# A change to a kernel

A Trainium2 kernel in raw Bass. Each change is traced through the code before it is run; then its result is given, and at the end why.

## The inputs

From the reference program:

~~~python
kernel_name = 'mk_macaron_d1_jaxref_r4_429858'
_drawn_inputs = setup_inputs
def setup_inputs(seed: int=0):
    np.random.seed(seed)
    _w = jnp.asarray
    def _L0_attn_setup():
        import jax, jax.numpy as jnp
        import numpy as np
        def _sin_rpe(Lq, d_model, dtype):
            inv_freq = 1.0 / 10000.0 ** (jnp.arange(0, d_model, 2, dtype=jnp.float32) / d_model)
            pos = jnp.arange(-(Lq - 1), Lq, dtype=jnp.float32)
            ang = pos[:, None] * inv_freq[None, :]
            emb = jnp.zeros((2 * Lq - 1, d_model), dtype=jnp.float32)
            emb = emb.at[:, 0::2].set(jnp.sin(ang)).at[:, 1::2].set(jnp.cos(ang))
            return emb.astype(dtype)
        def _rel_shift(x):
            B, H, Lq, Lr = x.shape
            xp = jnp.concatenate([jnp.zeros((B, H, Lq, 1), x.dtype), x], axis=-1)
            xp = xp.reshape(B, H, Lr + 1, Lq)
            return xp[:, :, 1:].reshape(B, H, Lq, Lr)[..., Lr - Lq:]
        key = jax.random.key(seed)
        ks = jax.random.split(key, 7)
        B, Lq, D, H = (1, 512, 256, 16)
        d_head = D // H
        s = 0.02
        return {'w': jax.random.normal(ks[0], (B, Lq, D), jnp.float32), 'Wq': jax.random.normal(ks[1], (D, D), jnp.float32) * s, 'Wk': jax.random.normal(ks[2], (D, D), jnp.float32) * s, 'Wv': jax.random.normal(ks[3], (D, D), jnp.float32) * s, 'Wr': jax.random.normal(ks[4], (D, D), jnp.float32) * s, 'u_bias': jax.random.normal(ks[5], (H, d_head), jnp.float32) * 0.02, 'v_bias': jax.random.normal(ks[6], (H, d_head), jnp.float32) * 0.02}
    _L0_attn_in = _L0_attn_setup()
    def _L0_ffn_setup():
        import jax, jax.numpy as jnp
        import numpy as np
        TOP_K = 2
        key = jax.random.key(seed)
        k1, k2, k3, k4 = jax.random.split(key, 4)
        B_, S, D = (4, 2048, 256)
        E, R = (8, 16)
        x = jax.random.normal(k1, (B_, S, D), dtype=jnp.float32)
        Wg = jax.random.normal(k2, (D, E), dtype=jnp.float32) * 0.02
        A = jax.random.normal(k3, (E, D, R), dtype=jnp.float32) * 0.02
        Bm = jax.random.normal(k4, (E, R, D), dtype=jnp.float32) * 0.02
        return {'x': x, 'Wg': Wg, 'A': A, 'B': Bm}
    _L0_ffn_in = _L0_ffn_setup()
    _d = {'L0_attn_w': _L0_attn_in['w'], 'L0_attn_Wq': _L0_attn_in['Wq'], 'L0_attn_Wk': _L0_attn_in['Wk'], 'L0_attn_Wv': _L0_attn_in['Wv'], 'L0_attn_Wr': _L0_attn_in['Wr'], 'L0_attn_u_bias': _L0_attn_in['u_bias'], 'L0_attn_v_bias': _L0_attn_in['v_bias'], 'L0_ffn_Wg': _L0_ffn_in['Wg'], 'L0_ffn_A': _L0_ffn_in['A'], 'L0_ffn_B': _L0_ffn_in['B']}
    _x0 = _d['L0_attn_w']
    _d['L0_attn_w'] = jax.random.normal(jax.random.fold_in(jax.random.key(seed), 1), (2, 2048, 256), dtype=_x0.dtype)
    del _x0
    return _d
def setup_inputs(seed=0):
    import zlib
    import numpy as np
    out = dict(_drawn_inputs(seed))
    spreads = {}
    factors = {'L0_attn_Wq': 8.0,
     'L0_attn_Wk': 8.0,
     'L0_attn_Wv': 7.583,
     'L0_attn_Wr': 8.0,
     'L0_attn_u_bias': 8.0,
     'L0_attn_v_bias': 8.0,
     'L0_ffn_Wg': 3.617,
     'L0_ffn_A': 3.114,
     'L0_ffn_B': 3.123}
    for name, (base, spread) in spreads.items():
        noise = np.random.default_rng([zlib.crc32(name.encode()), seed]).standard_normal(out[name].shape)
        drawn = base * np.exp(spread * noise) if base else spread * noise
        out[name] = jnp.asarray(drawn.astype(out[name].dtype))
    for name, factor in factors.items():
        out[name] = (out[name] * factor).astype(out[name].dtype)
    return out
~~~

## The kernel

This version passes the check below. Parts that the changes do not touch are left out, as marked.

~~~python
from contextlib import ExitStack
import concourse.bass as bass
from concourse import mybir
ALU = mybir.AluOpType
ACT = mybir.ActivationFunctionType
AX = mybir.AxisListType
F32 = mybir.dt.float32
BF16 = mybir.dt.bfloat16
U32 = mybir.dt.uint32
P = 128
Q_PARTS = (0, 0, 0, 1, 1, 2)
K_PARTS = (0, 1, 2, 0, 1, 0)
EPS = 1e-5
def build_program(nc, x, wq_t, wk_t, wv_t, wr_t, u_bias, v_bias, w_in, w_out, pos_t, ident, fold, iota, out):
    NB, L, D = x.shape
    E = iota.shape[2]
    ER = w_out.shape[0]
    R = ER // E
    H, DH = 16, D // 16
    KT = D // P
    NI = L // P
    NPOS = 2 * L
    WIN = L + P
    TG = 4
    GT = TG * P
    GB = L // GT
    NG = NB * GB
    HEADS = NB * H
    STACK = len(Q_PARTS) * DH
    VW = 32
    SCALE = float(DH) ** -0.5
    NEG = -3.0e38
    BANK = 512
    assert (P, D, DH, KT, ER) == (128, 256, 16, 2, 128)
    ctx = ExitStack()
    with ctx:
        def sb(name, shape, dt=F32):
            return ctx.enter_context(nc.sbuf_tensor(name, shape, dt))
        def sem(name):
            return ctx.enter_context(nc.semaphore(name))
        def banks(c, tag):
            return [c.enter_context(nc.psum_tensor(f"bank{i}_{tag}", [P, BANK], F32)) for i in range(8)]
        qu_parts = nc.dram_tensor("qu_parts", (3, HEADS * DH, L), BF16, kind="Internal").ap()
        qv_parts = nc.dram_tensor("qv_parts", (3, HEADS * DH, L), BF16, kind="Internal").ap()
        k_parts = nc.dram_tensor("k_parts", (3, HEADS * DH, L), BF16, kind="Internal").ap()
        pos_parts = nc.dram_tensor("pos_parts", (3, H * DH, NPOS), BF16, kind="Internal").ap()
        v_heads = nc.dram_tensor("v_heads", (HEADS, P, NI * VW), F32, kind="Internal").ap()
        x_one = nc.dram_tensor("x_one", (NB, L, D), F32, kind="Internal").ap()
        attended = nc.dram_tensor("attended", (HEADS, P, NI * DH), F32, kind="Internal").ap()
# ... lines 50 to 53 left out
        def token_tiles(ap):
            return ap.rearrange("b (n p) d -> p (b n) d", p=P)
        def by_head(ap):
            return ap.rearrange("p (h d) -> p h d", h=H)
        NORM_STEPS = 2 * TG + 1
        FFN_STEPS = NORM_STEPS + 3 * TG + 7
        LANES = 2
        NPAIR = GB // LANES
        def in_step(*lanes):
            while lanes:
                lanes = [lane for lane in lanes if next(lane, "ended") != "ended"]
        def ffn_buffers(c, bank, tag, lane):
            def s(name, shape, dt=F32):
                return c.enter_context(nc.sbuf_tensor(f"{name}_{tag}", shape, dt))
            return dict(
                bank=bank[4 * lane:4 * lane + 4],
                norm=s("normed", [P, TG, D]), norm_t=s("normed_t", [P, KT, GT]),
                stats=s("stats", [P, TG, 6]), mean_var=s("mean_var", [P, TG, 2]), rstd=s("rstd", [P, TG]),
                var=s("var", [P, TG]), root=s("root", [P, TG]),
                logits=s("logits", [P, TG, E]), top=s("top", [P, TG, 8]), top_i=s("top_i", [P, TG, 8], U32),
                top_f=s("top_f", [P, TG, 2]), diff=s("diff", [P, TG]), ex=s("ex", [P, TG]),
                den=s("den", [P, TG]), w=s("w_top", [P, 2, TG]), mask=s("mask", [P, 2, TG, E]),
                gate=s("gate", [P, TG, E]), hw=s("hw", [P, TG, ER]), hw_t=s("hw_t", [P, GT]))
        def ffn_sems(tag):
            names = ("var", "rooted", "normed", "norm_tp", "norm_t", "hidden", "diff", "exp", "gated", "gated_tp", "gated_t",
                     "ffn", "chain", "y")
            return {n: sem(f"{n}_{tag}") for n in names}
        def wait_apart(eng, semaphore, count):
            eng.wait_ge(semaphore, count)
            eng.nop(nofuse=True)
# ... lines 84 to 101 left out
        def pairs(one_bank, width):
            return one_bank[:, 0:2 * width].rearrange("p (t c) -> p t c", t=2)
        def root(act, B, S, no):
            act.wait_ge(S["var"], no)
            act.activation(B["root"][:, :], B["var"][:, :], ACT.Sqrt).then_inc(S["rooted"], 1)
# ... lines 107 to 178 left out
        def transpose_normed(pe, B, transposed):
            for kt in range(KT):
                for t in range(TG):
                    last = pe.matmul(B["bank"][kt][:, t * P:(t + 1) * P], lhsT=B["norm"][:, t, kt * P:(kt + 1) * P],
                                     rhs=ident_sb[:, :], is_transpose=True, start=True, stop=True)
                last.then_inc(transposed, 1)
# ... lines 185 to 207 left out
        with ExitStack() as c1:
            def s1(name, shape, dt=F32):
                return c1.enter_context(nc.sbuf_tensor(name, shape, dt))
# ... lines 211 to 215 left out
            NPJ = 2 * KT
            NSPLIT = 3 * KT
            NPC = NPOS // BANK
            NSTEP = NORM_STEPS + FFN_STEPS
            bank = banks(c1, "one")
            LB, LS = [], []
            for lane in range(LANES):
                tag = f"one{lane}"
                LB.append(dict(ffn_buffers(c1, bank, tag, lane), x_one=s1(f"x_one_sb{lane}", [P, TG, D]),
                               v=s1(f"v_sb{lane}", [P, H, TG, VW]), proj=s1(f"proj{lane}", [P, NPJ, BANK]),
                               part=s1(f"part{lane}", [P, NSPLIT, 3, BANK], BF16),
                               rest=s1(f"rest{lane}", [P, NSPLIT, BANK])))
                names = ("normed2", "norm2_tp", "norm2_t", "projected", "proj_out", "v_projected", "v_out",
# ... lines 229 to 236 left out
            def _(sp):
                def load_pos(c):
                    sp.dma_start(pos_sb[:, c % 2],
                                 pos_t[:, c * BANK:(c + 1) * BANK].rearrange("(k p) n -> p k n", p=P))\
                        .then_inc(pos_loaded[c % 2], 16)
                sp.dma_start(wr_sb[:, :, :], wr_t.rearrange("(k p) n -> p k n", p=P)).then_inc(w_loaded, 16)
                load_pos(0)
                load_pos(1)
                for dst, src in ((w_in_sb, w_in), (wq_sb, wq_t), (wk_sb, wk_t), (wv_sb, wv_t)):
                    sp.dma_start(dst[:, :, :], src.rearrange("(k p) n -> p k n", p=P)).then_inc(w_loaded, 16)
                for dst, src in ((w_out_sb, w_out), (ident_sb, ident), (fold_sb, fold), (iota_sb, iota)):
                    sp.dma_start(dst.ap(), src).then_inc(w_loaded, 16)
                with nc.allow_non_contiguous_dma(reason="512 biases"):
                    for i, b in enumerate((u_bias, v_bias)):
                        sp.dma_start(bias_sb[:, i, :], b.rearrange("(k p) -> p k", p=P)).then_inc(w_loaded, 16)
                for b in range(NB):
                    sp.dma_start(x_all[:, b * NI:(b + 1) * NI, :], x[b].rearrange("(n p) d -> p n d", p=P))\
                      .then_inc(x_loaded, 16)
                for S in LS:
                    for s in S["stored"] + [S["v_stored"], S["x_one_stored"]]:
                        sp.sem_inc(s, 16)
                for c in range(NPC):
                    for m, (B, S) in enumerate(zip(LB, LS)):
                        sp.wait_ge(S["part3"], c + 1)
                        sp.dma_start(pos_parts[:, m * P:(m + 1) * P,
                                               c * BANK:(c + 1) * BANK].rearrange("s r n -> r s n"),
                                     B["part"][:, 0]).then_inc(S["stored"][0], 16)
                    if c + 2 < NPC:
                        for S in LS:
                            sp.wait_ge(S["projected"], c + 1)
                        load_pos(c + 2)
                def stores(lane, b, q, n):
                    B, S = LB[lane], LS[lane]
                    sp.wait_ge(S["y"], (n + 1) * TG)
                    sp.dma_start(token_tiles(x_one)[:, bass.ds((b * GB + q) * TG, TG), :], B["x_one"][:, :, :])\
                      .then_inc(S["x_one_stored"], 16)
                    yield
                    for j in range(NSPLIT):
                        sp.wait_ge(S["part3"], n * NSPLIT + (NPC + j + 1))
                        dst = (qu_parts, qv_parts, k_parts)[j // KT]
                        rows = bass.ds(b * (H * DH) + (j % KT) * P, P)
                        sp.dma_start(dst[:, rows, bass.ds(q * GT, GT)].rearrange("s r n -> r s n"), B["part"][:, j])\
                          .then_inc(S["stored"][j], 16)
                        yield
                    sp.wait_ge(S["v_out"], (n + 1) * TG)
                    sp.dma_start(v_heads[bass.ds(b * H, H), :, bass.ds(q * (TG * VW), TG * VW)]
                                 .rearrange("h p n -> p h n"),
                                 B["v"][:, :, :, :].rearrange("p h t w -> p h (t w)")).then_inc(S["v_stored"], 16)
                with sp.Fori(0, NB) as b:
                    with sp.Fori(0, NPAIR) as pair:
                        in_step(*(stores(lane, b, pair * LANES + lane, b * NPAIR + pair) for lane in range(LANES)))
                for S in LS:
                    for j in range(NSPLIT):
                        sp.wait_ge(S["stored"][j], 16 * (1 + NB * NPAIR + (NPC if j == 0 else 0)))
                    sp.wait_ge(S["v_stored"], 16 * (1 + NB * NPAIR))
                    sp.wait_ge(S["x_one_stored"], 16 * (1 + NB * NPAIR))
            @block.tensor
            def _(pe):
                pe.wait_ge(w_loaded, 16 * 11)
                for c in range(NPC):
                    pe.wait_ge(pos_loaded[c % 2], 16 * (c // 2 + 1))
                    for m, (B, S) in enumerate(zip(LB, LS)):
                        if c:
                            pe.wait_ge(S["proj_out"], c)
                        for kt in range(KT):
                            last = pe.matmul(B["bank"][2][:, :], lhsT=wr_sb[:, kt, m * P:(m + 1) * P],
                                             rhs=pos_sb[:, c % 2, kt, :], start=(kt == 0), stop=(kt == KT - 1))
                        last.then_inc(S["projected"], 1)
                for S in LS:
                    pe.wait_ge(S["proj_out"], NPC)
                def group(lane, n):
                    B, S = LB[lane], LS[lane]
                    yield from ffn_pe(pe, B, S, n, w_in_sb, w_out_sb)
                    yield
                    pe.wait_ge(S["normed2"], n * TG + TG)
                    transpose_normed(pe, B, S["norm2_tp"])
                    yield
                    pe.wait_ge(S["norm2_t"], n * KT + KT)
                    for i in range(NPJ):
                        w_sb, m = (wq_sb, wk_sb)[i // KT], i % KT
                        for kt in range(KT):
                            last = pe.matmul(B["bank"][(2, 3, 0, 1)[i]][:, :], lhsT=w_sb[:, kt, m * P:(m + 1) * P],
                                             rhs=B["norm_t"][:, kt, :], start=(kt == 0), stop=(kt == KT - 1))
                        last.then_inc(S["projected"], 1)
                    yield
                    pe.wait_ge(S["proj_out"], n * NPJ + (NPC + KT))
                    for i in range(2):
                        for t in (2 * i, 2 * i + 1):
                            for kt in range(KT):
                                last = pe.matmul(pairs(B["bank"][2 + i], D)[:, t % 2, :],
                                                 lhsT=B["norm_t"][:, kt, t * P:(t + 1) * P],
                                                 rhs=wv_sb[:, kt, :], start=(kt == 0), stop=(kt == KT - 1))
                        last.then_inc(S["v_projected"], 1)
                    yield
                    pe.wait_ge(S["proj_out"], n * NPJ + (NPC + NPJ))
                    pe.wait_ge(S["v_out"], (n + 1) * TG)
                with pe.Fori(0, NB * NPAIR) as n:
                    in_step(*(group(lane, n) for lane in range(LANES)))
            @block.scalar
            def _(act):
                act.wait_ge(w_loaded, 16 * 11)
                for S in LS:
                    act.wait_ge(S["v_padded"], 2)
                for c in range(NPC):
                    for m, (B, S) in enumerate(zip(LB, LS)):
                        act.wait_ge(S["projected"], c + 1)
                        if c:
                            act.wait_ge(S["rest1"], c)
                        act.copy(B["proj"][:, 0, :], B["bank"][2][:, :]).then_inc(S["proj_out"], 1)
                        act.wait_ge(S["proj_out"], c + 1)
                        act.wait_ge(S["stored"][0], 16 * (c + 1))
                        act.activation(B["part"][:, 0, 0, :], B["proj"][:, 0, :], ACT.Identity, scale=-1.0, bias=0.0)\
                            .then_inc(S["part1"], 1)
                def group(lane, n):
                    B, S = LB[lane], LS[lane]
                    yield from ffn_act(act, B, S, n, 2 * n + 1)
                    yield
                    root(act, B, S, 2 * n + 2)
                    yield
                    for kt in range(KT):
                        act.wait_ge(S["norm2_tp"], n * KT + (kt + 1))
                        act.copy(B["norm_t"][:, kt, :], B["bank"][kt][:, :]).then_inc(S["norm2_t"], 1)
                    yield
                    act.wait_ge(S["rest1"], n * NSPLIT + NPC)
                    for i in range(NPJ):
                        act.wait_ge(S["projected"], n * NPJ + (NPC + i + 1))
                        act.copy(B["proj"][:, i, :], B["bank"][(2, 3, 0, 1)[i]][:, :]).then_inc(S["proj_out"], 1)
                    yield
                    for j in range(NSPLIT):
                        i = j % KT + (KT if j >= 2 * KT else 0)
                        act.wait_ge(S["proj_out"], n * NPJ + (NPC + i + 1))
                        act.wait_ge(S["stored"][j], 16 * (n + (1 + (NPC if j == 0 else 0))))
                        act.activation(B["part"][:, j, 0, :], B["proj"][:, i, :], ACT.Identity,
                                       scale=1.0 if j < 2 * KT else -1.0,
                                       bias=bias_sb[:, j // KT, i:i + 1] if j < 2 * KT else 0.0)\
                            .then_inc(S["part1"], 1)
                        yield
                    for t in range(TG):
                        act.wait_ge(S["v_projected"], 2 * n + (t // 2 + 1))
                        if t == 0:
                            act.wait_ge(S["v_stored"], 16 * (n + 1))
                        act.copy(B["v"][:, :, t, 0:DH], by_head(pairs(B["bank"][2 + t // 2], D)[:, t % 2, :]))\
                           .then_inc(S["v_out"], 1)
                with act.Fori(0, NB * NPAIR) as n:
                    in_step(*(group(lane, n) for lane in range(LANES)))
            @block.vector
            def _(dve):
                def rest_1(B, S, n, slot, i, by, op):
                    dve.wait_ge(S["part1"], n + 1)
                    dve.scalar_tensor_tensor(B["rest"][:, slot, :], B["proj"][:, i, :], by, B["part"][:, slot, 0, :],
                                             op, ALU.subtract).then_inc(S["rest1"], 1)
                dve.wait_ge(w_loaded, 16 * 11)
                for c in range(NPC):
                    for B, S in zip(LB, LS):
                        if c:
                            dve.wait_ge(S["part3"], c)
                        rest_1(B, S, c, 0, 0, -1.0, ALU.mult)
                for S in LS:
                    dve.wait_ge(S["part3"], NPC)
                dve.wait_ge(x_loaded, 16 * NB)
                def group(lane, b, q, n):
                    B, S = LB[lane], LS[lane]
                    base = n * NSTEP
                    def y_tile(t):
                        return by_head(B["x_one"][:, t, :])
                    yield from ffn_dve(dve, B, S, n, base, 2 * n + 1,
                                       lambda t: by_head(x_all[:, b * NI + q * TG + t, :]), y_tile, S["x_one_stored"])
                    yield
                    wait_apart(dve, S["y"], (n + 1) * TG)
                    yield from layer_norm(dve, B, S, base + FFN_STEPS, 2 * n + 2, y_tile, S["normed2"])
                    yield
                    for j in range(NSPLIT):
                        i = j % KT + (KT if j >= 2 * KT else 0)
                        dve.wait_ge(S["part3"], n * NSPLIT + (NPC + j - (NSPLIT - 1)))
                        rest_1(B, S, n * NSPLIT + (NPC + j), j, i,
                               bias_sb[:, j // KT, i:i + 1] if j < 2 * KT else -1.0,
                               ALU.add if j < 2 * KT else ALU.mult)
                        yield
                with dve.Fori(0, NB) as b:
                    with dve.Fori(0, NPAIR) as pair:
                        in_step(*(group(lane, b, pair * LANES + lane, b * NPAIR + pair) for lane in range(LANES)))
            @block.gpsimd
            def _(pool):
                for B, S in zip(LB, LS):
                    pool.memset(B["v"][:, :, :, DH:VW], 0.0).then_inc(S["v_padded"], 1)
                for B, S in zip(LB, LS):
                    pool.wait_ge(S["v_padded"], 1)
                    pool.memset(B["v"][:, :, :, DH:DH + 1], 1.0).then_inc(S["v_padded"], 1)
                def parts_2_and_3(B, S, n, slot):
                    wait_apart(pool, S["rest1"], n + 1)
                    pool.tensor_copy(B["part"][:, slot, 1, :], B["rest"][:, slot, :]).then_inc(S["part2"], 1)
                    pool.wait_ge(S["part2"], n + 1)
                    pool.tensor_tensor(B["part"][:, slot, 2, :], B["rest"][:, slot, :], B["part"][:, slot, 1, :],
                                       ALU.subtract).then_inc(S["part3"], 1)
                for c in range(NPC):
                    for B, S in zip(LB, LS):
                        parts_2_and_3(B, S, c, 0)
                with pool.Fori(0, NB * NPAIR) as n:
                    for j in range(NSPLIT):
                        for B, S in zip(LB, LS):
                            parts_2_and_3(B, S, n * NSPLIT + (NPC + j), j)
        with ExitStack() as c2:
            def s2(name, shape, dt=F32):
                return c2.enter_context(nc.sbuf_tensor(name, shape, dt))
            def ps2(name, width):
                return c2.enter_context(nc.psum_tensor(name, [P, width], F32))
            QUAD = 32
            MWIN = L + QUAD
            CLUSTER = 4
            MOVE_ORDER = [CLUSTER * c + i for i in range(CLUSTER) for c in range(QUAD // CLUSTER)]
            FT = 4
            SRC, DST, HALVES = 2, 3, 2
            NK, NH = L // BANK, 2
            HALF = L // NH
            TILES, GROUPS = HEADS * NI, HEADS * NI // FT
            ITEMS = FT * NK + 1
            NT = 12 * NI
            FIRST, STEPS = 4, 2
            PAIR = NB * NI
            POS_AHEAD, AC_AHEAD = 11, 2
            GQ = FT * P
            QVW = GQ + 16
            PSL = 4
            assert FIRST + STEPS * NT < TILES - 3 * NI // 2 and NT % (FT * DST) == 0 and NT % (2 * PAIR) == 0
            qu = [s2(f"qu{i}", [STACK, GQ], BF16) for i in range(2)]
            qv = [s2(f"qv{i}", [STACK, QVW], BF16) for i in range(2)]
            ks = [s2(f"ks{u}", [STACK, L], BF16) for u in range(2)]
            pos = [s2(f"pos{u}", [STACK, NPOS], BF16) for u in range(2)]
            vs = [s2(f"vs{u}", [P, NI, VW]) for u in range(2)]
            to_move = s2("to_move", [P, SRC * FT, MWIN])
            score = s2("score", [P, DST * FT, L])
            low = s2("low", [P, DST * FT, NH])
            prob_t = s2("prob_t", [P, PSL, BANK])
            acc_sb = s2("acc_sb", [P, FT * P])
            rden = s2("rden", [P, FT])
            head_out = s2("head_out", [P, 2, NI, DH])
            POS = [ps2(f"pos_bank{i}", BANK) for i in range(3)]
            AC = ps2("ac_bank", HALF)
            PT = [ps2(f"pt_bank{i}", BANK) for i in range(2)]
            ACC = ps2("acc_bank", FT * P)
            qu_loaded = [sem(f"qu_loaded{i}") for i in range(2)]
            qv_loaded = [sem(f"qv_loaded{i}") for i in range(2)]
            ks_loaded = [sem(f"ks_loaded{u}") for u in range(2)]
            pos_loaded = [sem(f"head_pos_loaded{u}") for u in range(2)]
            vs_loaded = [sem(f"vs_loaded{u}") for u in range(2)]
            output_stored = [sem(f"output_stored{u}") for u in range(2)]
            moved = [sem(f"moved{i}") for i in range(DST)]
            pos_full, pos_out = sem("pos_full"), sem("pos_out")
            ac_full, added, exped = sem("ac_full"), sem("added"), sem("exped")
            turned, weighed = sem("turned"), sem("weighed")
            copied, copied_act = sem("copied"), sem("copied_act")
            acc_out, fin_full, fin_used, inverted = sem("acc_out"), sem("fin_full"), sem("fin_used"), sem("inverted")
            block = c2.enter_context(nc.Block())
            NLOAD = 16 * len(Q_PARTS)
            def tile_steps(eng, body, past):
                for k in range(FIRST):
                    body(0, k)
                with eng.Fori(0, STEPS) as step:
                    for k in range(FIRST, FIRST + NT):
                        body(step, k)
                for k in range(FIRST, TILES - STEPS * NT + past):
                    body(STEPS, k)
            def there(step, n, per_step=NT, total=TILES):
                return not isinstance(step, int) or 0 <= step * per_step + n < total
            def group_there(step, j):
                return there(step, j, NT // FT, GROUPS)
            def head_there(step, h):
                return there(step, h, NT // NI, HEADS)
            def tile(step, k):
                return step * NT + k
            def group(step, j):
                return step * (NT // FT) + j
            def use_of_two(step, n, per_step):
                return step * (per_step // 2) + n // 2
            def wait_copied(eng, step, k, c):
                done, names = (copied_act, BY_ACT) if (k % FT, c) in BY_ACT else (copied, BY_DVE)
                eng.wait_ge(done, group(step, k // FT) * len(names) + (names.index((k % FT, c)) + 1))
            def use_of_dst(step, j):
                return step * (NT // FT // DST) + j // DST
            def slot(k):
                return k % (DST * FT)
            MADE_AT = (range(0), range(0, 6), range(6, 12), range(12, ITEMS))
            FOLD_AT = MADE_AT[1].stop
            ACT_COPIES = ((1, 3), (), (3,), (3,))
            COPIES = [(k, c) for k in range(FT) for c in range(NK)]
            BY_ACT = [(k, c) for k, c in COPIES if c in ACT_COPIES[k]]
            BY_DVE = [(k, c) for k, c in COPIES if c not in ACT_COPIES[k]]
            def fold_no(k):
                return (k - FT - 1) // FT
            def ring(m):
                return POS[(m + (m >= FOLD_AT)) % 3]
            def made_at(k, h):
                items = MADE_AT[k % FT]
                middle = (items.start + items.stop) // 2
                return range(items.start, middle) if h == 0 else range(middle, items.stop)
            @block.gpsimd
            def _(pool):
                def move(step, j):
                    wait_apart(pool, pos_out, group(step, j) * ITEMS + ITEMS)
                    if there(step, FT * (j - DST)):
                        wait_apart(pool, turned, tile(step, FT * (j - DST + 1)) * NK)
                    src, dst = j % SRC * FT, j % DST * FT
                    for s in MOVE_ORDER:
                        pool.dma_start(score[s::QUAD, dst:dst + FT, :],
                                       to_move[s::QUAD, src:src + FT, QUAD - 1 - s:QUAD - 1 - s + L])\
                            .then_inc(moved[j % DST], 16)
                for j in range(DST):
                    move(0, j)
                with pool.Fori(0, STEPS) as step:
                    for j in range(DST, DST + NT // FT):
                        move(step, j)
                for j in range(DST, GROUPS - STEPS * (NT // FT)):
                    move(STEPS, j)
            @block.sync
            def _(sp):
                def load_stacked(dst, src, order, row, lo, n, loaded):
                    for i, part in enumerate(order):
                        sp.dma_start(dst[i * DH:(i + 1) * DH, 0:n],
                                     src[part, bass.ds(row, DH), lo:lo + n]).then_inc(loaded, 16)
                def head(step, h):
                    return h % NB * H + step * (NT // PAIR) + h // NB
                def load_qu(step, j):
                    load_stacked(qu[j % 2], qu_parts, Q_PARTS, head(step, j // FT) * DH, j % FT * GQ, GQ, qu_loaded[j % 2])
                def load_qv(step, j):
                    load_stacked(qv[j % 2], qv_parts, Q_PARTS, head(step, j // FT) * DH, j % FT * GQ,
                                 GQ if j % FT == FT - 1 else QVW, qv_loaded[j % 2])
                def load_ks(step, h):
                    load_stacked(ks[h % 2], k_parts, K_PARTS, head(step, h) * DH, 0, L, ks_loaded[h % 2])
                def load_pos(step, pair, blocks):
                    for i in blocks:
                        sp.dma_start(pos[pair % 2][i * DH:(i + 1) * DH, :],
                                     pos_parts[K_PARTS[i], bass.ds((step * (NT // PAIR) + pair) * DH, DH), :])\
                            .then_inc(pos_loaded[pair % 2], 16)
                def load_vs(step, h):
                    sp.dma_start(vs[h % 2][:, :, :].rearrange("p t w -> p (t w)"),
                                 v_heads[bass.ds(head(step, h), 1), :, :].rearrange("o p n -> p (o n)"))\
                        .then_inc(vs_loaded[h % 2], 16)
                def store(step, h):
                    sp.dma_start(attended[bass.ds(head(step, h), 1), :, :].rearrange("o p n -> p (o n)"),
                                 head_out[:, h % 2].rearrange("p t d -> p (t d)")).then_inc(output_stored[h % 2], 16)
                POS_BLOCK_AT = (4, 6, 7, 8, 10, 11)
                def positions_made(step, k):
                    wait_apart(sp, pos_full, group(step, k // FT) * ITEMS + (k % FT + 1) * NK + (k % FT == FT - 1))
                def contents_made(step, k):
                    wait_apart(sp, ac_full, tile(step, k) * NH + NH)
                def body(step, k):
                    j = (k + POS_AHEAD + 5) // FT
                    if k % FT == 0 and group_there(step, j):
                        positions_made(step, k + POS_AHEAD)
                        load_qv(step, j)
                    pair = k // PAIR + 1
                    if k % PAIR in POS_BLOCK_AT and there(step, pair * PAIR):
                        if k % PAIR == POS_BLOCK_AT[0]:
                            positions_made(step, k + POS_AHEAD)
                        load_pos(step, pair, [POS_BLOCK_AT.index(k % PAIR)])
                    j = (k + AC_AHEAD + 5) // FT
                    if k % FT == 1 and group_there(step, j):
                        contents_made(step, k + AC_AHEAD)
                        load_qu(step, j)
                    h = (k + AC_AHEAD + 17) // NI
                    if k % NI == 13 and head_there(step, h):
                        contents_made(step, k + AC_AHEAD)
                        load_ks(step, h)
                    h = k // NI + 1
                    if k % NI == 0 and k and head_there(step, h):
                        wait_apart(sp, weighed, tile(step, k) * NK)
                        load_vs(step, h)
                    h = (k - 3) // NI - 1
                    if k % NI == 3 and head_there(step, h):
                        wait_apart(sp, fin_used, group(step, (h + 1) * FT))
                        store(step, h)
                for u in range(2):
                    sp.sem_inc(output_stored[u], 16)
                load_pos(0, 0, range(len(K_PARTS)))
                load_qv(0, 0)
                load_qv(0, 1)
                load_ks(0, 0)
                load_qu(0, 0)
                load_vs(0, 0)
                load_qu(0, 1)
                load_ks(0, 1)
                load_vs(0, 1)
                for j in (2, 3):
                    positions_made(0, FT * (j - 1) - 1)
                    load_qv(0, j)
                tile_steps(sp, body, 4)
                for u in range(2):
                    sp.wait_ge(output_stored[u], 16 * (HEADS // 2) + 16)
            @block.tensor
            def _(pe):
                def quads(dst, col, step, k, first, width):
                    u, i = k // PAIR % 2, k % NI
                    for row in range(0, P, QUAD):
                        moves = P - QUAD - row
                        split = min(max((i + 1) * P - moves - first, 0), width)
                        at = (NI - 1 - i) * P + moves + first
                        for lo, hi, ahead in ((0, split, 0), (split, width, 1)):
                            if hi > lo:
                                q0 = i % FT * P + row + ahead
                                last = pe.matmul(dst[row:row + QUAD, col + lo:col + hi],
                                                 lhsT=qv[k // FT % 2][:, q0:q0 + QUAD],
                                                 rhs=pos[u][:, at + lo:at + hi], start=True, stop=True)
                    return last
                def positions(step, j, m):
                    number = group(step, j) * ITEMS + m
                    k, c = j * FT + m // NK, m % NK
                    if m == 0:
                        pe.wait_ge(qv_loaded[j % 2], use_of_two(step, j, NT // FT) * NLOAD + NLOAD)
                    if m == 0 and k % PAIR == 0:
                        pe.wait_ge(pos_loaded[k // PAIR % 2], use_of_two(step, k // PAIR, NT // PAIR) * NLOAD + NLOAD)
                    if m == FOLD_AT + 2:
                        i = j - POS_AHEAD // FT - 2
                        if group_there(step, i):
                            pe.wait_ge(fin_used, group(step, i) + 1)
                    elif m == FOLD_AT or m == FOLD_AT + 1:
                        pe.wait_ge(pos_out, number - 1)
                    elif j or m > 2 or not isinstance(step, int):
                        pe.wait_ge(pos_out, number - 2)
                    if m < ITEMS - 1:
                        last = quads(ring(m), 0, step, k, c * BANK, BANK)
                    else:
                        for f in range(FT):
                            last = quads(ring(m), f * QUAD, step, j * FT + f, L, QUAD)
                    last.then_inc(pos_full, 1)
                def fold(step, k):
                    j = fold_no(k)
                    pe.wait_ge(acc_out, group(step, j) + 1)
                    if there(step, k + POS_AHEAD):
                        pe.wait_ge(pos_out, group(step, (k + POS_AHEAD) // FT) * ITEMS + (FOLD_AT - 2))
                    else:
                        pe.wait_ge(pos_out, GROUPS * ITEMS)
                        pe.wait_ge(fin_used, group(step, j))
                    for f in range(FT):
                        last = pe.matmul(POS[FOLD_AT % 3][:, f * VW:(f + 1) * VW],
                                         lhsT=acc_sb[:, f * P:(f + 1) * P], rhs=fold_sb[:, :], start=True, stop=True)
                    last.then_inc(fin_full, 1)
                def content(step, k, h):
                    u, i = k // NI % 2, k % NI
                    if h == 0 and k % FT == 0:
                        pe.wait_ge(qu_loaded[k // FT % 2], use_of_two(step, k // FT, NT // FT) * NLOAD + NLOAD)
                    if h == 0 and k % NI == 0:
                        pe.wait_ge(ks_loaded[u], use_of_two(step, k // NI, NT // NI) * NLOAD + NLOAD)
                    if k or h:
                        pe.wait_ge(added, tile(step, k) * NH + h)
                    for c in range(HALF // BANK):
                        first = h * HALF + c * BANK
                        last = pe.matmul(AC[:, c * BANK:(c + 1) * BANK],
                                         lhsT=qu[k // FT % 2][:, i % FT * P:(i % FT + 1) * P],
                                         rhs=ks[u][:, first:first + BANK], start=True, stop=True)
                    last.then_inc(ac_full, 1)
                def turn(step, k, c):
                    if c % 2 == 0:
                        pe.wait_ge(exped, tile(step, k) * NH + (c // 2 + 1))
                    if c > 1:
                        wait_copied(pe, step, k, c - 2)
                    elif there(step, k - 1):
                        wait_copied(pe, step, k - 1, c + 2)
                    for t in range(4):
                        last = pe.matmul(PT[c % 2][:, t * P:(t + 1) * P],
                                         lhsT=score[:, slot(k), c * BANK + t * P:c * BANK + (t + 1) * P],
                                         rhs=ident_sb[:, :], is_transpose=True, start=True, stop=True)
                    last.then_inc(turned, 1)
                def weigh(step, k, c):
                    f = k % FT
                    if c == 0 and k % NI == 0:
                        pe.wait_ge(vs_loaded[k // NI % 2], use_of_two(step, k // NI, NT // NI) * 16 + 16)
                    if c == 0 and f == 0 and there(step, k - FT):
                        pe.wait_ge(acc_out, group(step, k // FT))
                    wait_copied(pe, step, k, c)
                    for t in range(4):
                        last = pe.matmul(ACC[t * VW:(t + 1) * VW, f * P:(f + 1) * P],
                                         lhsT=vs[k // NI % 2][:, 4 * c + t, :], rhs=prob_t[:, c, t * P:(t + 1) * P],
                                         start=(c == 0), stop=(c == NK - 1))
                    last.then_inc(weighed, 1)
                def body(step, k):
                    n = k + POS_AHEAD
                    for h in range(2):
                        if there(step, k):
                            turn(step, k, 2 * h)
                            turn(step, k, 2 * h + 1)
                        weighs = k - 1 + h
                        if there(step, weighs):
                            weigh(step, weighs, 2 - 2 * h)
                            weigh(step, weighs, 3 - 2 * h)
                        if there(step, n):
                            for m in made_at(k, h):
                                positions(step, n // FT, m)
                        if h and k % FT == 1 and group_there(step, fold_no(k)):
                            fold(step, k)
                        if there(step, k + AC_AHEAD + h):
                            content(step, k + AC_AHEAD + h, 1 - h)
                for j in range((POS_AHEAD + 1) // FT):
                    for m in range(ITEMS):
                        positions(0, j, m)
                for k in range(AC_AHEAD):
                    for h in range(NH):
                        content(0, k, h)
                content(0, AC_AHEAD, 0)
                tile_steps(pe, body, 2)
            @block.scalar
            def _(act):
                act.sem_inc(fin_full, 1)
                def take(step, j, m):
                    if m == 0 and group_there(step, j - SRC):
                        act.wait_ge(moved[(j - SRC) % DST], use_of_dst(step, j - SRC) * (16 * QUAD) + 16 * QUAD)
                    act.wait_ge(pos_full, group(step, j) * ITEMS + (m + 1))
                    at, f, c = j % SRC * FT, m // NK, m % NK
                    if m < ITEMS - 1:
                        act.copy(to_move[:, at + f, c * BANK:(c + 1) * BANK], ring(m)[:, :]).then_inc(pos_out, 1)
                    else:
                        act.copy(to_move[:, at:at + FT, L:MWIN],
                                 ring(m)[:, 0:FT * QUAD].rearrange("p (f w) -> p f w", w=QUAD)).then_inc(pos_out, 1)
                def exponential(step, k, h):
                    if h == 0:
                        act.wait_ge(added, tile(step, k) * NH + NH)
                    cols = score[:, slot(k), h * HALF:(h + 1) * HALF]
                    act.activation(cols, cols, ACT.Exp, bias=low[:, slot(k), NH - 1:NH], scale=-1.0)\
                        .then_inc(exped, 1)
                def copy(step, k, c):
                    act.wait_ge(turned, tile(step, k) * NK + (c + 1))
                    if there(step, k - 1):
                        act.wait_ge(weighed, tile(step, k - 1) * NK + (c + 1))
                    act.copy(prob_t[:, c, :], PT[c % 2][:, :]).then_inc(copied_act, 1)
                def sums_out(step, k):
                    j = (k - FT) // FT
                    act.wait_ge(weighed, tile(step, k) * NK)
                    act.wait_ge(fin_full, group(step, j) + 1)
                    act.copy(acc_sb[:, :], ACC[:, :]).then_inc(acc_out, 1)
                def body(step, k):
                    n = k + POS_AHEAD
                    if there(step, k + 1):
                        exponential(step, k + 1, 0)
                    if k % FT == 0 and group_there(step, k // FT - 1):
                        sums_out(step, k)
                    for h in range(2):
                        if there(step, n):
                            for m in made_at(k, h):
                                take(step, n // FT, m)
                        if h == 0 and there(step, k) and 1 in ACT_COPIES[k % FT]:
                            copy(step, k, 1)
                        if h == 0 and there(step, k + 1):
                            exponential(step, k + 1, 1)
                        if h == 0 and there(step, k) and NK - 1 in ACT_COPIES[k % FT]:
                            copy(step, k, NK - 1)
                for j in range((POS_AHEAD + 1) // FT):
                    for m in range(ITEMS):
                        take(0, j, m)
                for h in range(NH):
                    exponential(0, 0, h)
                tile_steps(act, body, 1)
            @block.vector
            def _(dve):
                def add(step, k, h):
                    if h == 0 and k % FT == 0:
                        dve.wait_ge(moved[k // FT % DST], use_of_dst(step, k // FT) * (16 * QUAD) + 16 * QUAD)
                    if h:
                        dve.wait_ge(added, tile(step, k) * NH + h)
                    wait_apart(dve, ac_full, tile(step, k) * NH + (h + 1))
                    cols = score[:, slot(k), h * HALF:(h + 1) * HALF]
                    dve.tensor_tensor_reduce(cols, AC[:, :], cols, SCALE,
                                             low[:, slot(k), h - 1:h] if h else -NEG, ALU.add, ALU.min,
                                             low[:, slot(k), h:h + 1]).then_inc(added, 1)
                def copy(step, k, c):
                    dve.wait_ge(turned, tile(step, k) * NK + (c + 1))
                    if there(step, k - 1):
                        dve.wait_ge(weighed, tile(step, k - 1) * NK + (c + 1))
                    dve.tensor_copy(prob_t[:, c, :], PT[c % 2][:, :]).then_inc(copied, 1)
                def finish(step, k):
                    j, h = (k - FT - 2) // FT, (k - FT - 2) // NI
                    dve.wait_ge(fin_full, group(step, j) + 2)
                    fin = POS[FOLD_AT % 3][:, 0:FT * VW].rearrange("p (f w) -> p f w", w=VW)
                    dve.reciprocal(rden[:, :], fin[:, :, DH]).then_inc(inverted, 1)
                    if j % FT == 0:
                        dve.wait_ge(output_stored[h % 2], use_of_two(step, h, NT // NI) * 16 + 16)
                    dve.wait_ge(inverted, group(step, j) + 1)
                    dve.tensor_tensor(head_out[:, h % 2, j % FT * FT:j % FT * FT + FT, :], fin[:, :, 0:DH],
                                      rden[:, :].rearrange("p (f o) -> p f o", o=1).to_broadcast([P, FT, DH]),
                                      ALU.mult).then_inc(fin_used, 1)
                def body(step, k):
                    n = k + AC_AHEAD
                    if there(step, n):
                        add(step, n, 0)
                    if k % FT == 2 and group_there(step, (k - FT - 2) // FT):
                        finish(step, k)
                    for h in range(NH):
                        if h and there(step, n):
                            add(step, n, 1)
                        for c in (2 * h, 2 * h + 1):
                            if there(step, k) and c not in ACT_COPIES[k % FT]:
                                copy(step, k, c)
                for k in range(AC_AHEAD):
                    for h in range(NH):
                        add(0, k, h)
                tile_steps(dve, body, 3)
        with ExitStack() as c3:
            def s3(name, shape):
                return c3.enter_context(nc.sbuf_tensor(name, shape, F32))
            bank = banks(c3, "two")
            LB = [dict(ffn_buffers(c3, bank, f"two{lane}", lane), y=s3(f"y_sb{lane}", [P, TG, D])) for lane in range(LANES)]
            LS = [dict(ffn_sems(f"two{lane}"), y_stored=sem(f"y_stored{lane}")) for lane in range(LANES)]
            w_in_sb, w_out_sb = s3("w_in_sb2", [P, KT, E + ER]), s3("w_out_sb2", [P, D])
            x_all = s3("x_one_all", [P, NB * NI, D])
            attended_sb = s3("attended_sb", [P, HEADS, NI, DH])
            x_loaded, w_loaded2 = sem("x_one_loaded"), sem("w_loaded2")
            block = c3.enter_context(nc.Block())
            @block.sync
            def _(sp):
                for b in range(NB):
                    sp.dma_start(x_all[:, b * NI:(b + 1) * NI, :], token_tiles(x_one)[:, b * NI:(b + 1) * NI, :])\
                      .then_inc(x_loaded, 16)
                    sp.dma_start(attended_sb[:, b * H:(b + 1) * H].rearrange("p h t d -> p h (t d)"),
                                 attended[b * H:(b + 1) * H].rearrange("h p n -> p h n")).then_inc(x_loaded, 16)
                sp.dma_start(w_in_sb[:, :, :], w_in.rearrange("(k p) n -> p k n", p=P)).then_inc(w_loaded2, 16)
                sp.dma_start(w_out_sb[:, :], w_out).then_inc(w_loaded2, 16)
                for S in LS:
                    sp.sem_inc(S["y_stored"], 16)
                with sp.Fori(0, NB * NPAIR) as n:
                    for lane, (B, S) in enumerate(zip(LB, LS)):
                        sp.wait_ge(S["y"], (n + 1) * TG)
                        sp.dma_start(token_tiles(out)[:, bass.ds((n * LANES + lane) * TG, TG), :], B["y"][:, :, :])\
                          .then_inc(S["y_stored"], 16)
                for S in LS:
                    sp.wait_ge(S["y_stored"], 16 * (NB * NPAIR + 1))
            @block.tensor
            def _(pe):
                pe.wait_ge(w_loaded2, 16 * 2)
                with pe.Fori(0, NB * NPAIR) as n:
                    in_step(*(ffn_pe(pe, B, S, n, w_in_sb, w_out_sb) for B, S in zip(LB, LS)))
            @block.scalar
            def _(act):
                with act.Fori(0, NB * NPAIR) as n:
                    in_step(*(ffn_act(act, B, S, n, n + 1) for B, S in zip(LB, LS)))
            @block.vector
            def _(dve):
                dve.wait_ge(x_loaded, 16 * 2 * NB)
                def group(lane, b, q, n):
                    B, S = LB[lane], LS[lane]
                    base = n * (FFN_STEPS + TG) + TG
                    def x_tile(t):
                        return by_head(x_all[:, b * NI + q * TG + t, :])
                    for t in range(TG):
                        dve.tensor_tensor(x_tile(t), x_tile(t), attended_sb[:, bass.ds(b * H, H), q * TG + t, :],
                                          ALU.add).then_inc(S["chain"], 1)
                    yield
                    wait_apart(dve, S["chain"], base)
                    yield from ffn_dve(dve, B, S, n, base, n + 1, x_tile, lambda t: by_head(B["y"][:, t, :]),
                                       S["y_stored"])
                with dve.Fori(0, NB) as b:
                    with dve.Fori(0, NPAIR) as pair:
                        in_step(*(group(lane, b, pair * LANES + lane, b * NPAIR + pair) for lane in range(LANES)))
def position_table(length, width):
    import numpy as np
    power = 10000.0 ** (np.arange(0, width, 2) / width)
    inv_freq = np.float32(1.0) / power.astype(np.float32)
    angle = np.arange(-(length - 1), length, dtype=np.float32)[:, None] * inv_freq[None, :]
    table = np.zeros((2 * length - 1, width), np.float32)
    table[:, 0::2], table[:, 1::2] = np.sin(angle), np.cos(angle)
    rows = np.concatenate([table[length - 1:], np.zeros((1, width), np.float32), table[:length - 1]])
    return np.ascontiguousarray(rows.T)
def kernel(**inputs):
# ... lines 897 to 904 left out
    fold = np.tile(np.eye(32, dtype=np.float32), (4, 1))
# ... lines 906 to 917 left out
    args = {n: nc.dram_tensor(n, a.shape, mybir.dt.from_np(a.dtype), kind="ExternalInput").ap()
            for n, a in arrays.items()}
    out = nc.dram_tensor("out", x.shape, F32, kind="ExternalOutput").ap()
# ... lines 921 to 924 left out
~~~

## The check

Each version is built for the chip and then run in the instruction-level simulator with its race detector on. The run must end, and the outputs must be finite and agree with the reference within bounds. A version can fail by a data race, a semaphore race, a deadlock, NaN or inf, wrong values, a read of memory that it has not written, or a refusal by the build. The simulator fills memory that was never written with NaN and refuses most reads of bytes that still belong to an earlier tile.

## Change 1, to the kernel above

~~~diff
--- before.py
+++ after.py
@@ -549,8 +549,9 @@
                     move(STEPS, j)
             @block.sync
             def _(sp):
-                def load_stacked(dst, src, order, row, lo, n, loaded):
-                    for i, part in enumerate(order):
+                def load_stacked(dst, src, order, row, lo, n, loaded, blocks=range(len(Q_PARTS))):
+                    for i in blocks:
+                        part = order[i]
                         sp.dma_start(dst[i * DH:(i + 1) * DH, 0:n],
                                      src[part, bass.ds(row, DH), lo:lo + n]).then_inc(loaded, 16)
                 def head(step, h):
@@ -560,8 +561,8 @@
                 def load_qv(step, j):
                     load_stacked(qv[j % 2], qv_parts, Q_PARTS, head(step, j // FT) * DH, j % FT * GQ,
                                  GQ if j % FT == FT - 1 else QVW, qv_loaded[j % 2])
-                def load_ks(step, h):
-                    load_stacked(ks[h % 2], k_parts, K_PARTS, head(step, h) * DH, 0, L, ks_loaded[h % 2])
+                def load_ks(step, h, blocks):
+                    load_stacked(ks[h % 2], k_parts, K_PARTS, head(step, h) * DH, 0, L, ks_loaded[h % 2], blocks)
                 def load_pos(step, pair, blocks):
                     for i in blocks:
                         sp.dma_start(pos[pair % 2][i * DH:(i + 1) * DH, :],
@@ -574,7 +575,8 @@
                 def store(step, h):
                     sp.dma_start(attended[bass.ds(head(step, h), 1), :, :].rearrange("o p n -> p (o n)"),
                                  head_out[:, h % 2].rearrange("p t d -> p (t d)")).then_inc(output_stored[h % 2], 16)
-                POS_BLOCK_AT = (4, 6, 7, 8, 10, 11)
+                POS_BLOCK_AT = (20, 22, 23, 24, 26, 27)
+                KS_FIRST, KS_BLOCK_AT, VS_AT = 13, (0, 1, 2, 3, 5, 6), 6
                 def positions_made(step, k):
                     wait_apart(sp, pos_full, group(step, k // FT) * ITEMS + (k % FT + 1) * NK + (k % FT == FT - 1))
                 def contents_made(step, k):
@@ -593,12 +595,14 @@
                     if k % FT == 1 and group_there(step, j):
                         contents_made(step, k + AC_AHEAD)
                         load_qu(step, j)
-                    h = (k + AC_AHEAD + 17) // NI
-                    if k % NI == 13 and head_there(step, h):
-                        contents_made(step, k + AC_AHEAD)
-                        load_ks(step, h)
+                    at = (k + NI - KS_FIRST) % NI
+                    h = (k + NI - KS_FIRST) // NI + 1
+                    if at in KS_BLOCK_AT and h > 1 and head_there(step, h):
+                        if at == 0:
+                            contents_made(step, k + AC_AHEAD)
+                        load_ks(step, h, [KS_BLOCK_AT.index(at)])
                     h = k // NI + 1
-                    if k % NI == 0 and k and head_there(step, h):
+                    if k % NI == VS_AT and k > NI and head_there(step, h):
                         wait_apart(sp, weighed, tile(step, k) * NK)
                         load_vs(step, h)
                     h = (k - 3) // NI - 1
@@ -610,11 +614,11 @@
                 load_pos(0, 0, range(len(K_PARTS)))
                 load_qv(0, 0)
                 load_qv(0, 1)
-                load_ks(0, 0)
+                load_ks(0, 0, range(len(K_PARTS)))
                 load_qu(0, 0)
                 load_vs(0, 0)
                 load_qu(0, 1)
-                load_ks(0, 1)
+                load_ks(0, 1, range(len(K_PARTS)))
                 load_vs(0, 1)
                 for j in (2, 3):
                     positions_made(0, FT * (j - 1) - 1)
~~~

### Trace

1. Hunks in order.
- `load_stacked` gains `blocks`, and iterates `for i in blocks` with `part = order[i]`.
- `load_ks` takes `blocks`. It touches `ks[0..1]` and `ks_loaded`.
- `POS_BLOCK_AT` moves from (4,6,7,8,10,11) to (20,22,23,24,26,27). It touches `pos[0..1]` and `pos_loaded`. New constants `KS_FIRST`, `KS_BLOCK_AT` and `VS_AT` appear.
- The `ks` load is spread over six tiles, with its wait only at `at == 0`.
- The `vs` load moves from `k % NI == 0 and k` to `k % NI == VS_AT and k > NI`. It touches `vs` and `vs_loaded`.
- The initial `load_ks` calls pass `range(len(K_PARTS))`.

2. Constants. L=2048, NI=16, HEADS=32, TILES=512, FT=4, NK=4, NH=2, ITEMS=17, NT=192, PAIR=32, POS_AHEAD=11, AC_AHEAD=2, NLOAD=96. `tile_steps` runs k=0..3, then `Fori(0,2)` over k=4..195, then step 2 from k=4.

3. `load_stacked`. The default `range(6)` gives the same six DMAs as the old `enumerate`. Both `load_qv` and `load_qu` use the default. Each block adds 16, and six make 96 = NLOAD. The partition slices `i*DH:(i+1)*DH` are unchanged. This closes.

4. `ks` indices. At k=13, `at = (13+16-13)%16 = 0` and h = 16//16+1 = 2. The old form gave (13+2+17)//16 = 2, the same head. The later blocks come at k=14, 15, 16, 18, 19, where `at` is 1, 2, 3, 5, 6 and (k+3)//16 stays 1, so h=2. Is `ks[0]` free? The wait at k=13 is `contents_made(15)`, i.e. `ac_full` >= 32, which covers all of head 0. Later blocks sit behind it on the same queue. Step edge: k=189, 190, 191, 192, 194, 195 all lie in the loop with h=13, so all six blocks are issued. The `h > 1` test excludes only k below 13, and no k in 4..12 has `at` in the tuple (k=4 gives 7, k=12 gives 15). At k=0,2,3 it skips head 1, which is preloaded. The first use of head 2 is content(32,0), in the tensor body at k=29. The schedule for `ks` by itself is sound.

5. `pos` overwrite. Pair 1 goes into `pos[1]`, and pair 2 into `pos[0]` at k=52. The wait there is `positions_made(63)`, which covers all of pair 1, so pair 0 is finished. There is no overwrite hazard.

6. `pos` deadline. When does the tensor queue first need pair 1? `positions` waits at `m == 0 and k % PAIR == 0`, i.e. tile 32, group 8. The tensor body works on n=k+11, and `made_at(k,0)` with k%4==1 is range(0,3). So body k=21, h=0 calls `positions(step, 8, 0)`, which executes `pe.wait_ge(pos_loaded[1], 0*96 + 96)`. Until k=20 nothing incremented `pos_loaded[1]`, because the prologue loads only pair 0 into `pos[0]`.

7. What does sync do around k=20? At k=20, `positions_made(31)` asks for `pos_full` up to group 7's end. Group 7 is made in tensor bodies k=17,18,19, so this is met. Block 0 is issued and `pos_loaded[1]` reaches 16. At k=21, k%FT==1 and j=(21+2+5)//4=7, so `contents_made(step, 23)` waits for `ac_full` >= 23*2+2 = 48. Blocks 1..5 come at k=22,23,24,26,27, all after that wait on the same in-order instruction stream.

8. Who raises `ac_full` to 48? The prologue makes contents of tiles 0, 1 and (2,0). Body k then makes `content(k+2, 1)` for h=0 and `content(k+3, 0)` for h=1. Increment number 48 is content(23,1), which is in tensor body k=21, h=0. Inside that half the order is turn, weigh, positions, then content. The `positions` call of step 6 comes first and is blocked.

9. Could the matmul be issued around the wait? The wait is in the tensor stream before content(23,1). The Trainium skill describes only LDWEIGHTS being pulled ahead, with MATMULs starting and completing in program order, so nothing reorders content(23,1) past it. No other engine increments `ac_full`, and no other queue loads `pos`. The tensor queue holds for 96 with 16 delivered, sync holds for 48 with 47 delivered, and each needs the other. The cycle does not depend on timing.

10. Did the old positions avoid this? Old blocks ended at k=11. The waits of sync bodies up to k=11 need contents up to tile 11 and positions up to tile 15 (k=4), or up to tile 19 for the `load_qv` at k=8. All are produced by tensor body 11, well before 21. The difference is therefore the new placement.

11. `vs` placement. At k=22, h=2, and the wait is `weighed` >= 88, past head 0's 64, so the overwrite is safe. The first use is at tile 32. The step edge is a question: loop k covers 4..195, and head 13 would be loaded at global tile 198, which is step 1, k=6. There `k > NI` is false, since k is the Python index and not the global tile. So head 13 is never loaded (step 0 stops at k=182, h=12). Then `vs_loaded[1]` lags by 16, and a later wait sees a short count. The same skip occurs for step 2, k=6. It is a second fault, but it lies far behind tile 21. The old test `k % NI == 0 and k` caught k=192 and had no such hole.

12. `store` and `qu`/`qv` are unchanged in position. Phase one, which contains omitted helper lines (ffn_act, ffn_dve, ffn_pe, layer_norm), is not altered by the diff. No new operand type, bank or buffer appears.

13. Weighing. The certain and earliest fault is the circular wait in step 0 at k=21: tensor on `pos_loaded[1]`, sync on `ac_full`. The missing `vs` head 13 ranks after it. No data race precedes it, since the moved loads each sit behind a sufficient wait. The forecast is a hang.

Verdict before the run: it deadlocks (chance of passing: 2 in 100).

### Result

The version deadlocked.

~~~text
DeadlockException: Deadlock detected!
simulate(): machine quiescent with 6 timeline(s) still parked — deadlock:
  Core 0: PE waits for SP, SP waits for PE.
  The program has branches, so an instruction said to be still to come may never run.
  Core 0: PE is stuck at I-57244 (FusedRegOps, just before kernel.py:640): head_pos_loaded1 (Sem179) is 16 and must be >= 96. SP I-5050 (DMACopy, kernel.py:568) adds 16 on each pass of its loop, and SP is stuck in that loop at I-5058; 29 more instructions would add to it.
  Core 0: SP is stuck at I-5058 (EventSemaphore, just before kernel.py:555): ac_full (Sem189) is 47 and must be >= 48. PE I-8492 (Matmult, kernel.py:687) adds 1 on each pass of its loop, and PE is stuck in that loop at I-57244; 626 more instructions would add to it.
  Core 0: PL is stuck at I-1699 (EventSemaphore, just before kernel.py:540): pos_out (Sem188) is 136 and must be >= 153. ACT I-38387 (TensorCopy, kernel.py:749) adds 1 on each pass of its loop, and ACT is stuck in that loop at I-38979; 1291 more instructions would add to it.
  Core 0: DVE is stuck at I-47908 (EventSemaphore, just before kernel.py:800): ac_full (Sem189) is 47 and must be >= 48. PE I-8492 (Matmult, kernel.py:687) adds 1 on each pass of its loop, and PE is stuck in that loop at I-57244; 626 more instructions would add to it.
  Core 0: ACT is stuck at I-38979 (TensorCopy, kernel.py:749): pos_full (Sem187) is 136 and must be >= 137. PE I-8588 (Matmult, kernel.py:640) adds 1 on each pass of its loop, and PE is stuck in that loop at I-57244; 1291 more instructions would add to it.
~~~

## Trying a fix

Steps 6 to 9 found this cycle: PE needs head_pos_loaded1 at 96 but has 16, and SP needs ac_full at 48 but has 47. The POS_BLOCK_AT line must precede body 21; its old values do. Step 11's missing head 13 needs VS_AT below FIRST, hence 3.

~~~diff
--- before.py
+++ after.py
@@ -576,6 +576,6 @@
                     sp.dma_start(attended[bass.ds(head(step, h), 1), :, :].rearrange("o p n -> p (o n)"),
                                  head_out[:, h % 2].rearrange("p t d -> p (t d)")).then_inc(output_stored[h % 2], 16)
-                POS_BLOCK_AT = (20, 22, 23, 24, 26, 27)
-                KS_FIRST, KS_BLOCK_AT, VS_AT = 13, (0, 1, 2, 3, 5, 6), 6
+                POS_BLOCK_AT = (4, 6, 7, 8, 10, 11)
+                KS_FIRST, KS_BLOCK_AT, VS_AT = 13, (0, 1, 2, 3, 5, 6), 3
                 def positions_made(step, k):
                     wait_apart(sp, pos_full, group(step, k // FT) * ITEMS + (k % FT + 1) * NK + (k % FT == FT - 1))
~~~

All six pos blocks are issued by sync body 11, before tensor body 21 waits for 96. The vs loads fall at k=19 through 195, so heads 2 to 13 are loaded in each pass, and step 2 adds heads 2 to 7. The new risk is the later weighed wait at k=195, which tensor body 195 meets before it needs a later load. The spread ks loads stay behind their first wait, so a pass is likely. Chance of passing: 93 in 100.

The patched version passed the check.

The run confirms that the two edited lines together pass; it was not on a chip. They cure the circular wait, and by the code also the missing head 13, which no run tested alone. The `pos` move is given up, and the `vs` load comes at 3, not 6. "needs VS_AT below FIRST" is too strong: it holds only while `k > NI` and the preload `load_vs(0, 1)` stay. Positions up to 20 could also avoid the circular wait.

## Why change 1 failed

The rule comes from the code: each engine meets its waits in program order, and a load split into blocks must be issued whole before its queue waits for work that the consumer does after its own wait for the full count. Before the change all six blocks were issued by k=11, behind waits that tensor bodies up to 11 satisfy.

The second rule, read from the code and not run by itself, is that `k` restarts at `FIRST` on each pass. A load point below `FIRST` is therefore reached at k=192 or later, as the old test at k=192 was. A chip would hang on the first fault too: these are real semaphore waits, and the Trainium skill's page on debugging hangs names unsatisfiable waits as a cause.

The trace in hindsight. The forecast of a hang was right. Steps 6 to 9 decided it, and the message shows the same counts.

Step 11's second fault is real in the code, but the failing run stopped before it. In the patched version `VS_AT` is 3, so k=195 of the first pass loads head 13 and the guard `k > NI` skips only k=3, whose head is preloaded.

The failing run reached the moved `ks` loads of step 4 for head 2 only: all six blocks, at k=13 to 19, are issued before sync stops at k=21. The patched version keeps that spreading and passes.

To carry over. When a load is split into blocks issued at later steps, list every wait of the issuing queue up to the last block, those ahead of the first block included, and check that each can be met without the consumer passing its wait for the full count. In a loop whose index restarts, test a guard such as `k > NI` on the later passes too.
